# A change to a kernel

A Trainium2 kernel in raw Bass. Each change is traced through the code before it is run; then its result is given, and at the end why.

## The inputs

From the reference program:

~~~python
kernel_name = 'mk_seq_postln_d1_jaxref_r4_0fdc2e'
_drawn_inputs = setup_inputs
def setup_inputs(seed: int=0):
    np.random.seed(seed)
    _w = jnp.asarray
    def _L0_attn_setup():
        import jax, jax.numpy as jnp
        import numpy as np
        LN_EPS = 1e-05
        def _phi(x):
            return jax.nn.elu(x) + 1.0
        key = jax.random.key(seed)
        ks = jax.random.split(key, 5)
        B, N, D = (4, 2048, 256)
        s = 1.0 / np.sqrt(D)
        return {'H': jax.random.normal(ks[0], (B, N, D), dtype=jnp.float32), 'W_qkv': jax.random.normal(ks[1], (3 * D, D), dtype=jnp.float32) * s, 'b_qkv': jax.random.normal(ks[2], (3 * D,), dtype=jnp.float32) * 0.01, 'W_proj': jax.random.normal(ks[3], (D, D), dtype=jnp.float32) * s, 'b_proj': jax.random.normal(ks[4], (D,), dtype=jnp.float32) * 0.01, 'gamma': jnp.ones((D,), dtype=jnp.float32), 'beta': jnp.zeros((D,), dtype=jnp.float32)}
    _L0_attn_in = _L0_attn_setup()
    def _L0_ffn_setup():
        import jax, jax.numpy as jnp
        import numpy as np
        B, S, H = (4, 512, 256)
        E = 8
        GS = 2
        NG = E // GS
        F = int(H * 4 * (2.0 / 3.0))
        key = jax.random.key(seed)
        ks = jax.random.split(key, 7)
        sc_h = 1.0 / np.sqrt(H)
        sc_f = 1.0 / np.sqrt(F)
        return {'x': jax.random.normal(ks[0], (B, S, H), dtype=jnp.float32), 'Wr': jax.random.normal(ks[1], (H, E), dtype=jnp.float32) * sc_h, 'br': jnp.zeros((E,), dtype=jnp.float32), 'W_up': jax.random.normal(ks[2], (NG, H, F), dtype=jnp.float32) * sc_h, 'b_up': jax.random.normal(ks[3], (NG, F), dtype=jnp.float32) * 0.01, 'W_down': jax.random.normal(ks[4], (E, F, H), dtype=jnp.float32) * sc_f, 'b_down': jax.random.normal(ks[5], (E, H), dtype=jnp.float32) * 0.01}
    _L0_ffn_in = _L0_ffn_setup()
    _d = {'L0_attn_H': _L0_attn_in['H'], 'L0_attn_W_qkv': _L0_attn_in['W_qkv'], 'L0_attn_b_qkv': _L0_attn_in['b_qkv'], 'L0_attn_W_proj': _L0_attn_in['W_proj'], 'L0_attn_b_proj': _L0_attn_in['b_proj'], 'L0_attn_gamma': _L0_attn_in['gamma'], 'L0_attn_beta': _L0_attn_in['beta'], 'L0_ffn_Wr': _L0_ffn_in['Wr'], 'L0_ffn_br': _L0_ffn_in['br'], 'L0_ffn_W_up': _L0_ffn_in['W_up'], 'L0_ffn_b_up': _L0_ffn_in['b_up'], 'L0_ffn_W_down': _L0_ffn_in['W_down'], 'L0_ffn_b_down': _L0_ffn_in['b_down']}
    _x0 = _d['L0_attn_H']
    _d['L0_attn_H'] = jax.random.normal(jax.random.fold_in(jax.random.key(seed), 1), (1, 4096, 256), dtype=_x0.dtype)
    del _x0
    return _d
def setup_inputs(seed=0):
    import zlib
    import numpy as np
    out = dict(_drawn_inputs(seed))
    spreads = {'L0_attn_gamma': (1.0, 0.2), 'L0_attn_beta': (0.0, 0.1), 'L0_ffn_br': (0.0, 0.1)}
    factors = {'L0_ffn_b_up': 25.214, 'L0_ffn_b_down': 8.0}
    for name, (base, spread) in spreads.items():
        noise = np.random.default_rng([zlib.crc32(name.encode()), seed]).standard_normal(out[name].shape)
        drawn = base * np.exp(spread * noise) if base else spread * noise
        out[name] = jnp.asarray(drawn.astype(out[name].dtype))
    for name, factor in factors.items():
        out[name] = (out[name] * factor).astype(out[name].dtype)
    return out
~~~

## The kernel

This version passes the check below. Parts that the changes do not touch are left out, as marked.

~~~python
from contextlib import ExitStack
import numpy as np
import concourse.bass as bass
from concourse import mybir
P = 128
ALU = mybir.AluOpType
ACT = mybir.ActivationFunctionType
AX = mybir.AxisListType
F32 = mybir.dt.float32
BF16 = mybir.dt.bfloat16
I32 = mybir.dt.int32
N = 4096
D = 256
C = D // P
HEADS = 16
HD = D // HEADS
HH = HEADS // C
TB = 4
BLK = TB * P
NT = N // P
NB = NT // TB
E = 8
GS = 2
G = E // GS
F = int(D * 4 * (2.0 / 3.0))
FT = -(-F // P)
FR = F - (FT - 1) * P
KSEL = N // E
KT = KSEL // P
# ... lines 30 to 37 stand in the diff
LATE = E - GS
# ... lines 39 to 44 stand in the diff
C_TILE = C_FOUR + KT
C_PART = C_TILE + NT
C_HALF = C_PART + 1
# ... lines 48 to 53 left out
R_ALL = R_BR + E
PER = N // 2 // P
PARTS = 3
HALF = PER // TB
def constants():
    p = np.arange(P)
# ... lines 60 to 67 stand in the diff
    c[:, C_TILE:C_TILE + NT] = np.arange(NT)
    c[:, C_PART] = p
    c[:, C_HALF:C_HALF + 2 * TB] = -0.5
# ... lines 71 to 78 stand in the diff
            return ctx.enter_context(nc.sbuf_tensor(name, shape, dt))
        def sem(name):
            return ctx.enter_context(nc.semaphore(name))
        table = nc.dram_tensor("table", [N, ROW], F32, kind="Internal").ap()
# ... lines 83 to 89 stand in the diff
        wr_s = sb("wr_s", [P, C, E])
        bq_s = sb("bq_s", [P, C])
        bv_s = sb("bv_s", [1, D])
        bup_s = sb("bup_s", [P, G, FT])
        h_all = sb("h_all", [P, NT, HC])
        ht_all = sb("ht_all", [P, C, N])
        heads = sb("heads", [P, NT, D])
        early = heads[:].rearrange("p t d -> p (t d)")
        ht_ring = early[:, 0:2 * C * BLK].rearrange("p (a c n) -> p a c n", a=2, c=C)
        kx, kneg, kexp = (early[:, at * D:(at + 4) * D].rearrange("p (a d) -> p a d", a=2) for at in (8, 12, 16))
        key = early[:, 20 * D:28 * D].rearrange("p (a u d) -> p a u d", a=4, u=2)
# ... lines 101 to 104 left out
        qrel = sb("qrel", [P, C, BLK])
        qexp = sb("qexp", [P, C, BLK])
# ... lines 107 to 120 left out
        bp_left = sb("bp_left", [P, D])
        bp_parts = sb("bp_parts", [PARTS * 32, D], BF16)
        pick_parts = sb("pick_parts", [PARTS * 32, P], BF16)
# ... lines 124 to 158 stand in the diff
        idp = sb("idp", [P, 2 * KT])
        idx = sb("idx", [P, E, KT], I32)
        gate = sb("gate", [P, E, KT])
        wup_s = sb("wup_s", [P, C, F])
        wdn_s = sb("wdn_s", [P, FT, D])
        xg = sb("xg", [P, 2, KT, ROW])
        xgt = sb("xgt", [P, C, KSEL])
        yb = sb("yb", [P, KT, D])
        y_late = early[:, 0:KT * D].rearrange("p (j d) -> p j d", j=KT)
# ... lines 168 to 174 stand in the diff
        s_stood = sem("s_stood")
        s_keyw = sem("s_keyw")
        s_rows = sem("s_rows")
        s_wts = sem("s_wts")
# ... lines 179 to 219 left out
        s_lg = sem("s_lg")
        s_soft = sem("s_soft")
        s_exp = sem("s_exp")
# ... lines 223 to 233 stand in the diff
        s_pickmm = sem("s_pickmm")
        s_slot = sem("s_slot")
        s_spare = sem("s_spare")
        s_iotas = sem("s_iotas")
# ... lines 238 to 240 left out
        s_hot = sem("s_hot")
# ... lines 242 to 269 left out
        ident = cs[:, C_ID:C_ID + P]
        table_t = table.rearrange("(s p) c -> p s c", p=P)
# ... lines 272 to 313 left out
        def _(sp):
# ... lines 315 to 355 left out
            def store(m, u):
                stand(sp, s_x1, TB * m + (u + 1 + TB))
                tile = TB * m + u
                sp.dma_start(table_t[:, bass.ds(tile, 1), 0:D], x1[:, u:u + 1, :]).then_inc(s_x1out[u], 16)
                sp.dma_start(ysum_t[:, bass.ds(tile, 1), :], x1[:, u:u + 1, :]).then_inc(s_x1out[u], 16)
            def regroup(row, t):
                sp.dma_start(att[:, t % TB:t % TB + 1, :], heads[:, bass.ds(row, 1), :]).then_inc(s_attin[t % TB], 16)
            def move(n, t, kind):
# ... lines 364 to 366 left out
                if has_row(kind, t, 0) and not (kind in ("begin", "again") if t == 0 else kind in ("attended", "last")):
                    if t == 1 and kind in ("begin", "again"):
                        sp.wait_ge(s_att, (PER if kind == "begin" else NT) + 2)
                    stand(sp, s_turnmm, row)
                    regroup(row + 3, t + 3)
# ... lines 372 to 380 stand in the diff
                    load_up(e // GS)
                sp.wait_ge(s_dmm, KT * e)
                load_down(e)
# ... lines 384 to 386 left out
            for b in range(NB):
                tiles = slice(b * TB, (b + 1) * TB)
                sp.dma_start(h_all[:, tiles, 0:D], ysum_t[:, tiles, :]).then_inc(s_yin[b], 16)
            def store_block(b):
                tiles = slice(b * TB, (b + 1) * TB)
# ... lines 392 to 395 left out
            sp.wait_ge(s_dmm, KT * (E - 1))
# ... lines 397 to 408 left out
        def _(pe):
            def keys(i, j, kind):
                bank = j % 2
                if has(kind, j, 0):
# ... lines 413 to 415 left out
                    for u in range(2):
                        for c in range(C):
                            at = (2 * (j % 2) + u) * P
                            mm = pe.matmul(ps[:, bank, u * D:(u + 1) * D], ht_ring[:, j // 2, c, at:at + P],
                                           wqkv_s[:, c, D:2 * D], start=(c == 0), stop=(c == C - 1))
                    mm.then_inc(s_kmm, 1)
                if has(kind, j, 2):
# ... lines 423 to 429 left out
                    for u in range(2):
                        for c in range(C):
                            begins = kind == "first" and back == 0 and u == 0
                            ends_ = kind == "drain" and j == 1 and u == 1
                            mm = pe.matmul(ps[:, 2 + c, 0:HC], key[:, back % 4, u, c * P:(c + 1) * P],
# ... lines 435 to 437 left out
            def queries(n, m):
                for c in range(C):
                    mm = pe.matmul(ps[:, m, :], wqkv_s[:, c, m * P:(m + 1) * P], ht_all[:, c, bass.ds(n * BLK, BLK)],
# ... lines 441 to 454 left out
            for c in range(C):
                mm = pe.transpose(ps[0:1, 5, c * P:(c + 1) * P], kh[:, c, D:D + 1], ident)
            mm.then_inc(s_khtmm, 1)
            pe.wait_ge(s_kht, 2)
            for c in range(C):
                half = slice(c * P, (c + 1) * P)
# ... lines 461 to 463 left out
                mm = pe.matmul(ps[:, 6, half], k1row[:, half], bv_s[:, half], start=False, stop=True)
            mm.then_inc(s_kvmm, 1)
            def turn_tiles(n, t, kind):
# ... lines 467 to 470 left out
                if has_row(kind, t, 0):
# ... lines 472 to 477 left out
                    for c in range(C):
                        mm = pe.transpose(ps[:, 4, c * P:(c + 1) * P], source[:, c * P:(c + 1) * P], ident)
                    turns = 1
                if has_row(kind, t, 5):
                    pe.wait_ge(s_x1, row - 4 + TB)
                    for c in range(C):
                        mm = pe.transpose(ps[:, 4, D + c * P:D + (c + 1) * P], x1[:, (t - 5) % TB, c * P:(c + 1) * P], ident)
# ... lines 485 to 487 left out
            def tokens(n, t, kind):
                row = TB * (n - HALF) + t
                if attends(kind):
# ... lines 491 to 493 left out
                    for c in range(C):
                        mm = pe.matmul(ps[:, 2 + t % 2, c * (P + HH):(c + 1) * (P + HH)], qt[:, c, t * P:(t + 1) * P],
# ... lines 496 to 499 left out
                if has_row(kind, t, 6):
                    pe.wait_ge(s_turned, row + 1)
                    for c in range(C):
                        mm = pe.matmul(ps[:, 7, bass.ds((row - 6) * E, E)], turned[:, (t - 1) % TB, C + c, :], wr_s[:, c, :],
                                       start=(c == 0), stop=(c == C - 1))
                    mm.then_inc(s_lmm, 1)
                if has_row(kind, t, 1):
                    pe.wait_ge(s_turned, row + 1)
                    pe.wait_ge(s_zg, row)
                    bank = ps[:, 5 + (t - 1) % 2, 0:D]
                    pe.matmul(bank, pick_parts[:], bp_parts[:], start=True, stop=False)
                    for c in range(C):
                        mm = pe.matmul(bank, turned[:, (t - 1) % TB, c, :], wp_s[:, c, :], start=False, stop=(c == C - 1))
                    mm.then_inc(s_zmm, 1)
# ... lines 514 to 518 left out
                if kind == "begin" and t == 0:
                    turn_tiles(n, t, kind)
# ... lines 521 to 541 stand in the diff
                    mm = pe.matmul(ps[:, 6, 0:2 * KT], hot[:, :, s], pay[:, s].rearrange("p w k -> p (w k)"),
                                   start=(s == 0), stop=(s == NT - 1))
                mm.then_inc(s_idmm, 1)
            def turn(e):
                if e:
                    pe.wait_ge(s_gat[e % 2], 16 * KT * (e // 2 + e % 2))
                for k in range(KT):
                    if e == 0:
                        pe.wait_ge(s_first[k], 16)
                    for c in range(C):
                        mm = pe.transpose(ps[:, 2 + c, k * P:(k + 1) * P], xg[:, e % 2, k, c * P:(c + 1) * P], ident)
                mm.then_inc(s_xtmm, 1)
            def expert(e):
                last = e == E - 1
# ... lines 556 to 558 left out
                for f in range(FT):
                    width = P if f < FT - 1 else FR
                    pe.wait_ge(s_mid, e * FT + (f + 1))
                    for c in range(C):
# ... lines 563 to 569 stand in the diff
                pe.wait_ge(s_wdn, 32 * e + 32)
                for j in range(KT):
                    if last:
                        bank = (4, 5, 2, 3)[j]
                    else:
                        bank = 4 + j % 2
                    if not last or j < 2:
                        pe.wait_ge(s_y, e * KT + (j + 1))
                    for f in range(FT):
                        rows_ = P if f < FT - 1 else FR + 1
                        if j == 0:
                            pe.wait_ge(s_mid, e * FT + (f + 3))
# ... lines 582 to 590 stand in the diff
        @block.vector
        def _(dve):
            dve.memset(h_all[:, :, D:HC], 1.0).then_inc(s_ones, 1)
            dve.sem_inc(s_kx, 2)
            def keys(i, j, kind):
                if has(kind, j, 0):
# ... lines 597 to 599 left out
                    dve.tensor_tensor(kx[:, j % 2, :].rearrange("p (u d) -> p u d", u=2),
                                      ps[:, j % 2, :].rearrange("p (u d) -> p u d", u=2),
                                      rw[:, R_BK:R_BK + D].unsqueeze(1).to_broadcast([P, 2, D]), ALU.add).then_inc(s_kx, 1)
# ... lines 603 to 617 left out
            done = 1
            for part in range(1, PARTS):
                at = slice(32 * part, 32 * part + 32)
# ... lines 621 to 629 left out
            def make_q(n, half):
# ... lines 631 to 633 left out
                dve.scalar_tensor_tensor(out=qt[:, :, cols], in0=qexp[:, :, cols], scalar=1.0, in1=qrel[:, :, cols],
                                         op0=ALU.min, op1=ALU.add).then_inc(s_q, 1)
# ... lines 636 to 639 left out
            dve.wait_ge(s_wts, 16 * 9)
            for c in range(C):
                dve.tensor_scalar(kvk[:, c, P:P + HH], cs[:, C_HEAD8:C_HEAD8 + HH], kh[:, c, D:D + 1], None, ALU.mult)
# ... lines 643 to 648 left out
            dve.tensor_tensor(kvk[:, :, 0:P], ps[:, 6, 0:D].rearrange("p (c v) -> p c v", c=C),
                              cs[:, C_HEAD:C_HEAD + P].unsqueeze(1).to_broadcast([P, C, P]), ALU.mult).then_inc(s_kv, 1)
# ... lines 651 to 657 stand in the diff
                    u = (t - 3) % TB
                    dve.wait_ge(s_rs, tile - 2)
# ... lines 660 to 664 left out
                    dve.scalar_tensor_tensor(out=us[:, u, :], in0=zg[:, u, :], scalar=rstd[:, (t - 2) % TB, 0:1],
                                             in1=h_all[:, bass.ds(tile - 3, 1), 0:D].rearrange("p a d -> p (a d)"),
                                             op0=ALU.mult, op1=ALU.add).then_inc(s_us, 1)
                    dve.wait_ge(s_us, tile - 2)
                    dve.bn_stats(st[:, 1, :], us[:, u, :]).then_inc(s_st2, 1)
                if attends(kind):
                    dve.wait_ge(s_amm, TB * n + (t + 1))
                    bank = ps[:, 2 + t % 2, 0:C * (P + HH)].rearrange("p (c w) -> p c w", c=C)
                    dve.tensor_scalar(den[:, t].rearrange("p (c h) -> p c h", c=C), bank[:, :, P:P + HH], 1e-6, None,
# ... lines 674 to 687 left out
                if attends(kind):
# ... lines 689 to 691 left out
                    dve.tensor_tensor(heads[:, PER * w:PER * (w + 1), :].rearrange("p (c h) (j d) -> p c h j d", c=C, j=PER)[:, :, :, j, :].rearrange("p c h j d -> p c h (j d)"),
                                      bank[:, :, 0:P].rearrange("p c (h d) -> p c h d", h=HH),
                                      rden[:, t, :].rearrange("p (c h) -> p c h", c=C).unsqueeze(3).to_broadcast([P, C, HH, HD]),
                                      ALU.mult).then_inc(s_att, 1)
                if prefetches(kind) and t >= TB // 2:
                    make_q(n + 1, t - TB // 2)
                if has_row(kind, t, 1):
                    dve.wait_ge(s_mv, tile)
                    dve.scalar_tensor_tensor(out=zg[:, u, :], in0=z_bank, scalar=mv[:, t, 0, 0:1], in1=rw[:, R_GAMMA:R_GAMMA + D],
                                             op0=ALU.subtract, op1=ALU.mult).then_inc(s_zg, 1)
# ... lines 702 to 704 left out
            wide = [P, NT, E]
            dve.wait_ge(s_lmm, NT)
            dve.tensor_tensor(lg[:], ps[:, 7, 0:NT * E].rearrange("p (s e) -> p s e", e=E),
                              rw[:, R_BR:R_BR + E].unsqueeze(1).to_broadcast([P, NT, E]), ALU.add).then_inc(s_lg, 1)
# ... lines 709 to 788 stand in the diff
                dve.wait_ge(s_idp, e + 1)
                dve.scalar_tensor_tensor(out=idx[:, e, :], in0=idp[:, 0:KT], scalar=float(P), in1=idp[:, KT:2 * KT],
                                         op0=ALU.mult, op1=ALU.add).then_inc(s_idx, 1)
            def gates(e):
                if e == 0:
                    for j in range(KT):
                        dve.wait_ge(s_first[j], 16)
                else:
# ... lines 797 to 815 stand in the diff
                if first:
                    dve.wait_ge(s_fmv, first)
                for t in range(count):
                    dve.bn_stats(fst[:, t, :], row(t)).then_inc(s_fst, 1)
                for t in range(count):
# ... lines 821 to 825 left out
            def late_sum(e, j, out_):
                bank = (4, 5, 2, 3)[j] if e == E - 1 else 4 + j % 2
                dve.wait_ge(s_dmm, KT * e + (j + 1))
                dve.scalar_tensor_tensor(out=out_[:, j, :], in0=ps[:, bank, 0:D], scalar=gate[:, e, j:j + 1],
                                         in1=y_late[:, j, :], op0=ALU.mult, op1=ALU.add).then_inc(s_y, 1)
# ... lines 831 to 852 left out
        def _(act):
# ... lines 854 to 867 left out
            def tokens(n, t, kind):
                tile = TB * (n - HALF) + t
                first = 0 if has_row(kind, t, 0) else C
                last = 2 * C if has_row(kind, t, 5) else C
                if first < last:
                    act.wait_ge(s_turnmm, tile + 1)
                    act.copy(turned[:, t, first:last, :].rearrange("p c k -> p (c k)"), ps[:, 4, first * P:last * P]).then_inc(s_turned, 1)
                if has_row(kind, t, 4):
                    act.wait_ge(s_shift2, tile - 3)
                    act.wait_ge(s_x1out[t], 32 * (n - HALF))
                    act.activation(x1[:, t, :], us[:, t, :], ACT.Identity, bias=shift2[:, (t - 1) % TB:(t - 1) % TB + 1],
# ... lines 879 to 884 left out
            act.wait_ge(s_wts, 16 * 9)
            for m in range(C):
# ... lines 887 to 895 stand in the diff
                    act.copy(xgt[:, c, :], ps[:, 2 + c, :]).then_inc(s_xt, 1)
            def up(e, f):
                width = P if f < FT - 1 else FR
                act.wait_ge(s_umm, FT * e + (f + 1))
                act.activation(mid[0:width, f, :], ps[0:width, f % 2, :], ACT.Silu,
                               bias=bup_s[0:width, e // GS, f:f + 1]).then_inc(s_mid, 1)
            def expert(e):
                for f in range(FT):
                    up(e, f)
                turn(e + 1)
            act.sem_inc(s_mid, 2)
            turn(0)
            for e in range(LATE):
                expert(e)
            def normed(tile, out_, in_):
# ... lines 911 to 928 left out
        def _(pool):
            def tokens(n, t, kind):
                tile = TB * (n - HALF) + t
                first = 0 if has_row(kind, t, 1) else 1
                last = 2 if has_row(kind, t, 3) else 1
                if first < last:
                    if last == 2:
# ... lines 936 to 938 left out
                    pool.tensor_tensor(ve[:, t, first:last], mv[:, t, first:last, 1], cs[:, C_EPS:C_EPS + last - first],
                                       ALU.add).then_inc(s_ve, 1)
                    if last == 2:
                        pool.tensor_tensor(nm[:, t:t + 1], mv[:, t, 1, 0:1], cs[:, C_NEG:C_NEG + 1], ALU.mult).then_inc(s_nm, 1)
                    pool.wait_ge(s_ve, tile)
                    pool.tensor_tensor(rstd[:, t, first:last], ve[:, t, first:last], cs[:, C_HALF:C_HALF + last - first],
                                       ALU.pow).then_inc(s_rs, 1)
                if last == 2:
# ... lines 947 to 952 stand in the diff
                pool.wait_ge(s_khmm, pair + 1)
                pool.tensor_tensor(tiles, tiles, tiles, ALU.add).then_inc(s_x2late, 1)
                pool.wait_ge(s_x2late, 2 * (pair - NT // 2 + 4) + 1)
                pool.tensor_tensor(tiles, tiles, rw[:, R_BETA:R_BETA + D].unsqueeze(1).to_broadcast([P, 2, D]),
                                   ALU.add).then_inc(s_x2late, 1)
            pool.wait_ge(s_wts, 16 * 9)
# ... lines 959 to 965 stand in the diff
                    pool.wait_ge(s_gate, e - 1)
                pool.wait_ge(s_idx, e + 1)
                for j in range(KT):
                    pool.indirect_dma_start(out=xg[:, e % 2, j, :], out_offset=None, in_=table[:, :],
                                            in_offset=bass.IndirectOffsetOnAxis(ap=idx[:, e, j:j + 1], axis=0)).then_inc(s_gat[e % 2] if e else s_first[j], 16)
            def add_rows(e):
                pool.wait_ge(s_y, KT * e + (KT + 2))
                for j in range(KT):
                    pool.indirect_dma_start(out=ysum[:, :], out_offset=bass.IndirectOffsetOnAxis(ap=idx[:, e, j:j + 1], axis=0),
                                            in_=yb[:, j, :], in_offset=None, compute_op=ALU.add).then_inc(s_add, 16)
# ... lines 976 to 983 left out
            def factors(first, count):
                at = slice(first, first + count)
# ... lines 986 to 1023 left out
def kernel(L0_attn_H, L0_attn_W_qkv, L0_attn_b_qkv, L0_attn_W_proj, L0_attn_b_proj, L0_attn_gamma, L0_attn_beta,
# ... lines 1025 to 1032 left out
    cst, steps = constants()
# ... lines 1034 to 1056 left out
        args.append(nc.dram_tensor(name, a.shape, mybir.dt.from_np(a.dtype), kind="ExternalInput").ap())
# ... lines 1058 to 1061 left out
~~~

## The check

Each version is built for the chip and then run in the instruction-level simulator with its race detector on. The run must end, and the outputs must be finite and agree with the reference within bounds. A version can fail by a data race, a semaphore race, a deadlock, NaN or inf, wrong values, a read of memory that it has not written, or a refusal by the build. The simulator fills memory that was never written with NaN and refuses most reads of bytes that still belong to an earlier tile.

## Change 1, to the kernel above

~~~diff
--- before.py
+++ after.py
@@ -30,8 +30,8 @@
 EPS = 1e-5
 ROW = D + E
 HC = D + 2
+EH = E // 2
 CH = 2 * P
-NCH = N // CH
 BITS = 30
 RB = 2
 ROUNDS = BITS // RB
@@ -39,6 +39,14 @@
 NORMS = NT + GS * KT
 CAND = (1 << RB) - 1
 HIGH = (BITS - 16) // RB
+LANES = CAND + 2
+ABOVE = float(1 << 17)
+RB2 = 3
+ROUNDS2 = BITS // RB2
+CAND2 = (1 << RB2) - 1
+S_SIGN, S_LIMIT, S_ROUND = 0, LANES, LANES + CAND
+S_STEP2 = S_ROUND + 2 * LANES * (ROUNDS + 2)
+S_ALL = S_STEP2 + ROUNDS2 * CAND2
 C_ID, C_HEAD, C_SAME, C_BEFORE, C_IOTA = (P * i for i in range(5))
 C_HEAD8 = 5 * P
 C_FOUR = C_HEAD8 + HH
@@ -60,8 +68,10 @@
     c = np.zeros((P, C_ALL), np.float32)
     c[:, C_ID:C_ID + P] = np.eye(P)
     c[:, C_HEAD:C_HEAD + P] = p[:, None] // HD == p // HD
-    c[:, C_SAME:C_SAME + P] = p[:, None] % E == p % E
-    c[:, C_BEFORE:C_BEFORE + P] = (p[:, None] % E == p % E) & (p[:, None] < p)
+    tile = p // EH
+    order = tile % PER * 2 + tile // PER
+    c[:, C_SAME:C_SAME + P] = p[:, None] % EH == p % EH
+    c[:, C_BEFORE:C_BEFORE + P] = (p[:, None] % EH == p % EH) & (order[:, None] < order)
     c[:, C_IOTA:C_IOTA + P] = p
     c[:, C_HEAD8:C_HEAD8 + HH] = p[:, None] // HD == np.arange(HH)
     c[:, C_FOUR:C_FOUR + KT] = np.arange(KT)
@@ -71,8 +81,17 @@
     c[:, C_EPS:C_EPS + 2 * TB] = EPS
     c[:, C_NEG:C_NEG + 2 * TB] = -1.0
     c[:, C_PICK:C_PICK + P] = ((p % 32 == 0) & (p // 32 < PARTS))[:, None]
-    steps = [j << (BITS - RB * (r + 1)) for r in range(ROUNDS) for j in range(1, CAND + 1)]
-    return c, np.tile(np.array(steps, np.int32), (P, 1))
+    sign = [1.0] * (CAND + 1) + [-1.0]
+    steps = sign + [KSEL - 0.5] * (CAND - 1) + [2.0 * KSEL - N - 1.0]
+    for base, bits in ((0, BITS - 16), (1, 16)):
+        for r in range(bits // RB + 1):
+            step = 1 << (bits - RB * (r + 1)) if r < bits // RB else 0
+            start = base if r == 0 else 0
+            steps += [step * g for g in sign]
+            steps += [start + step * q for q in range(CAND + 1)] + [0.5 - start - step * CAND]
+    second = [j << (BITS - RB2 * (r + 1)) for r in range(ROUNDS2) for j in range(1, CAND2 + 1)]
+    line = np.concatenate([np.array(steps, np.float32), np.array(second, np.int32).view(np.float32)])
+    return c, np.tile(line, (P, 1))
 def build(nc, x, xt, xtq, wqkv, bq, bv, wp, rows, wr, wup, bup, wdn, cst, steps, out):
     with ExitStack() as ctx:
         def sb(name, shape, dt=F32):
@@ -83,7 +102,7 @@
         ysum = nc.dram_tensor("ysum", [N, D], F32, kind="Internal").ap()
         ps = ctx.enter_context(nc.psum_tensor("ps", [P, 8, 512], F32))
         cs = sb("cs", [P, C_ALL])
-        stp = sb("stp", [P, ROUNDS * CAND], I32)
+        stp = sb("stp", [P, S_ALL])
         rw = sb("rw", [P, R_ALL])
         wqkv_s = sb("wqkv_s", [P, C, 3 * D])
         wp_s = sb("wp_s", [P, C, D])
@@ -124,35 +143,44 @@
         lg = sb("lg", [P, NT, E])
         mx = sb("mx", [P, NT])
         sm = sb("sm", [P, NT])
-        prob = sb("prob", [P, NT, E])
-        sv = sb("sv", [P, CH])
-        cand = sb("cand", [P, CAND], I32)
-        thr = sb("thr", [P, 1 + CAND])
+        shifted = sb("shifted", [P, NT, E])
+        prob = sb("prob", [P, 2, NT, EH])
+        search = qrel[:].rearrange("p c n -> p (c n)").rearrange("p (a n) -> p a n", n=P)
+        high_i, low_i = (search[:, a, :].bitcast(I32) for a in range(2))
+        high, low, over, low_key, signs = (search[:, a, :] for a in range(2, 7))
+        junk = qexp[:].rearrange("p c n -> p (c n)").rearrange("p (a n) -> p a n", n=P)
+        cand = sb("cand", [P, LANES])
+        ahead = sb("ahead", [P, LANES])
+        kept = sb("kept", [P, CAND])
+        level = sb("level", [P, 1])
         cnt = sb("cnt", [P, CAND], BF16)
+        sv2 = sb("sv2", [P, P])
+        cand2 = sb("cand2", [P, CAND2], I32)
+        thr2 = sb("thr2", [P, 1 + CAND2])
+        cnt2 = sb("cnt2", [P, CAND2], BF16)
+        junk2 = sb("junk2", [P, CAND2, P], BF16)
         totals = sb("totals", [P, 2], BF16)
         same = sb("same", [P, P], BF16)
         before = sb("before", [P, P], BF16)
-        sv_high = sb("sv_high", [P, CH], BF16)
-        junk = sb("junk", [P, CAND, CH])
-        junk_high = junk[:].rearrange("p a n -> p (a n)")[:, 0:CAND * CH // 2].bitcast(BF16).rearrange("p (a n) -> p a n", n=CH)
-        chosen = sb("chosen", [P, CH])
-        place = sb("place", [P, CH])
-        above = sb("above", [P, CH])
-        equal = sb("equal", [P, CH])
-        nabove = sb("nabove", [P, CH])
-        nequal = sb("nequal", [P, CH])
+        chosen = sb("chosen", [P, P])
+        place = sb("place", [P, P])
+        above = sb("above", [P, P])
+        equal = sb("equal", [P, P])
+        nabove = sb("nabove", [P, P])
+        nequal = sb("nequal", [P, P])
         capped = junk[:, 0, :]
         taken = junk[:, 1, :]
         ends = sb("ends", [P, 4])
         need = sb("need", [P, 1])
-        slot_i = sb("slot_i", [P, CH], I32)
-        part_i = sb("part_i", [P, CH], I32)
+        slot_i = sb("slot_i", [P, P], I32)
+        part_i = sb("part_i", [P, P], I32)
         part_f = sb("part_f", [P, E, NT], BF16)
-        four_i = sb("four_i", [P, CH], I32)
-        four_f = sb("four_f", [P, CH])
+        four_i = sb("four_i", [P, P], I32)
+        four_f = sb("four_f", [P, E, NT])
         dead = ht_all[:].rearrange("p c n -> p (c n)")
         mid = dead[:, 0:FT * KSEL].rearrange("p (f k) -> p f k", f=FT)
         hot = dead[:, FT * KSEL:FT * KSEL + NT * P // 2].bitcast(BF16).rearrange("p (k s) -> p k s", s=NT)
+        iotas = sb("iotas", [P, P, NT], BF16)
         spare = sb("spare", [P, 1])
         eq4 = sb("eq4", [P, NT, KT])
         pay = sb("pay", [P, NT, 2, KT], BF16)
@@ -168,7 +196,6 @@
         y_last = early[:, 6 * KT * D:7 * KT * D].rearrange("p (j d) -> p j d", j=KT)
         o_late = early[:, KT * D:3 * KT * D].rearrange("p (k j d) -> p k j d", k=GS, j=KT)
         stats = early[:, 3 * KT * D:4 * KT * D]
-        iotas = early[:, 4 * KT * D:4 * KT * D + P * NT // 2].bitcast(BF16).rearrange("p (k s) -> p k s", s=NT)
         fst = stats[:, 0:TB * 6].rearrange("p (t s) -> p t s", t=TB)
         fmv = stats[:, 32:32 + 2 * NORMS].rearrange("p (t s) -> p t s", s=2)
         fve, frs, fmr, fnm = (stats[:, at:at + NORMS] for at in range(32 + 2 * NORMS, 32 + 6 * NORMS, NORMS))
@@ -223,11 +250,20 @@
         s_prob = sem("s_prob")
         s_probout = sem("s_probout")
         s_svmm = sem("s_svmm")
-        s_thr = sem("s_thr")
-        s_kept = sem("s_kept")
+        s_high = sem("s_high")
+        s_low = sem("s_low")
+        s_key_low = sem("s_key_low")
         s_cand = sem("s_cand")
-        s_high = sem("s_high")
+        s_ahead = sem("s_ahead")
+        s_level = sem("s_level")
         s_cnt = sem("s_cnt")
+        s_sign = sem("s_sign")
+        s_sv2 = sem("s_sv2")
+        s_thr2 = sem("s_thr2")
+        s_cand2 = sem("s_cand2")
+        s_cnt2 = sem("s_cnt2")
+        s_tot2 = sem("s_tot2")
+        s_kept2 = sem("s_kept2")
         s_tot = sem("s_tot")
         s_sel = sem("s_sel")
         s_pick = sem("s_pick")
@@ -372,9 +408,10 @@
             for t in range(TB):
                 sp.sem_inc(s_x1out[t], 32)
             tile_steps(sp, move)
-            sp.wait_ge(s_prob, 1)
-            with nc.allow_non_contiguous_dma(reason="eight probabilities a token"):
-                sp.dma_start(table_t[:, :, D:ROW], prob[:]).then_inc(s_probout, 16)
+            for h in range(2):
+                sp.wait_ge(s_prob, h + 1)
+                with nc.allow_non_contiguous_dma(reason="four probabilities a token"):
+                    sp.dma_start(table_t[:, :, D + EH * h:D + EH * (h + 1)], prob[:, h]).then_inc(s_probout, 16)
             for e in range(1, E - 1):
                 if e % GS == 0:
                     sp.wait_ge(s_umm, FT * e)
@@ -521,21 +558,26 @@
             pe.wait_ge(s_kv, 1)
             pe.wait_ge(s_parts, 8)
             tile_steps(pe, tokens)
-            pe.wait_ge(s_prob, 1)
             for h in range(2):
-                mm = pe.transpose(ps[:, 0, h * P:(h + 1) * P], prob[:, h * NCH:(h + 1) * NCH, :].rearrange("p i e -> p (i e)"), ident)
-            mm.then_inc(s_svmm, 1)
-            with pe.Fori(0, ROUNDS // 5) as turn:
-                for k in range(5):
-                    pe.wait_ge(s_cnt, 5 * turn + (k + 1))
-                    pe.matmul(ps[:, 1, 0:CAND], same[:], cnt[:], start=True, stop=True).then_inc(s_tot, 1)
-            pe.wait_ge(s_sel, 1)
-            pe.matmul(ps[:, 1, 0:1], same[:], totals[:, 0:1], start=True, stop=True)
-            pe.matmul(ps[:, 1, 1:3], before[:], totals[:], start=True, stop=True).then_inc(s_tot, 1)
-            pe.wait_ge(s_pick, 11)
-            for h in range(2):
-                mm = pe.transpose(ps[:, 0, h * P:(h + 1) * P], place[:, h * P:(h + 1) * P], ident)
-            mm.then_inc(s_pickmm, 1)
+                pe.wait_ge(s_prob, h + 1)
+                pe.transpose(ps[:, 7 * h, 0:P], prob[:, h].rearrange("p s e -> p (s e)"), ident).then_inc(s_svmm, 1)
+            for r in range(ROUNDS):
+                pe.wait_ge(s_cnt, r + 1)
+                pe.wait_ge(s_sign, r + 1)
+                pe.matmul(ps[:, 1, 0:CAND], same[:], cnt[:], start=True, stop=True).then_inc(s_tot, 1)
+            def totals_of(h):
+                pe.wait_ge(s_sel, h + 1)
+                bank = 7 if h else 1
+                pe.matmul(ps[:, bank, 0:1], same[:], totals[:, 0:1], start=True, stop=True)
+                pe.matmul(ps[:, bank, 1:3], before[:], totals[:], start=True, stop=True).then_inc(s_tot, 1)
+            def places_of(h):
+                pe.wait_ge(s_pick, 11 * h + 11)
+                pe.transpose(ps[:, 7 if h else 0, CH:CH + P], place[:], ident).then_inc(s_pickmm, 1)
+            def count_second(r):
+                pe.wait_ge(s_cnt2, r + 1)
+                pe.matmul(ps[:, 7, 0:CAND2], same[:], cnt2[:], start=True, stop=True).then_inc(s_tot2, 1)
+            totals_of(0)
+            places_of(0)
             def lists(e):
                 pe.wait_ge(s_hot, e + 1)
                 for s in range(NT):
@@ -563,7 +605,13 @@
                         mm = pe.matmul(ps[0:width, f % 2, :], wup_s[:, c, f * P:f * P + width], xgt[:, c, :],
                                        start=(c == 0), stop=(c == C - 1))
                     mm.then_inc(s_umm, 1)
-                if e + 2 < E:
+                    if e < 2 and f in (3, FT - 1):
+                        count_second(2 + 4 * e + f // 4)
+                    if e == 2 and f == 1:
+                        totals_of(1)
+                    if e == 2 and f == 3:
+                        places_of(1)
+                if e + 2 < E and e != 2:
                     lists(e + 2)
                 if not last:
                     turn(e + 1)
@@ -582,9 +630,15 @@
                         mm = pe.matmul(ps[:, bank, 0:D], mid[0:rows_, f, j * P:(j + 1) * P], wdn_s[0:rows_, f, :],
                                        start=(f == 0), stop=(f == FT - 1))
                     mm.then_inc(s_dmm, 1)
+                    if e < 2 and j % 2:
+                        count_second(4 + 4 * e + j // 2)
+                    if e == 2 and j == 0:
+                        lists(4)
             lists(0)
+            for r in range(2):
+                count_second(r)
+            turn(0)
             lists(1)
-            turn(0)
             pe.wait_ge(s_midone, 1)
             for e in range(E):
                 expert(e)
@@ -651,7 +705,7 @@
             dve.tensor_copy(pick_parts[:], cs[0:PARTS * 32, C_PICK:C_PICK + P]).then_inc(s_parts, 1)
             dve.tensor_copy(same[:], cs[:, C_SAME:C_SAME + P])
             dve.tensor_copy(before[:], cs[:, C_BEFORE:C_BEFORE + P])
-            dve.memset(thr[:], 0.0).then_inc(s_thr, 1)
+            dve.memset(thr2[:], 0.0).then_inc(s_thr2, 1)
             def tokens(n, t, kind):
                 tile = TB * (n - HALF) + t
                 if has_row(kind, t, 3):
@@ -709,80 +763,123 @@
             dve.wait_ge(s_lg, 1)
             dve.tensor_reduce(mx[:], lg[:], AX.X, ALU.max).then_inc(s_soft, 1)
             dve.wait_ge(s_soft, 1)
-            dve.tensor_tensor(prob[:], lg[:], mx[:].unsqueeze(2).to_broadcast(wide), ALU.subtract).then_inc(s_soft, 1)
+            dve.tensor_tensor(shifted[:], lg[:], mx[:].unsqueeze(2).to_broadcast(wide), ALU.subtract).then_inc(s_soft, 1)
             dve.memset(mid[0:64, FT - 1, :], 1.0).then_inc(s_midone, 1)
             dve.wait_ge(s_exp, 1)
             dve.tensor_reduce(sm[:], lg[:], AX.X, ALU.add).then_inc(s_soft, 1)
             dve.wait_ge(s_soft, 3)
             dve.reciprocal(mx[:], sm[:]).then_inc(s_soft, 1)
             dve.wait_ge(s_soft, 4)
-            dve.tensor_tensor(prob[:], lg[:], mx[:].unsqueeze(2).to_broadcast(wide), ALU.mult).then_inc(s_prob, 1)
+            for h in range(2):
+                dve.tensor_tensor(prob[:, h], lg[:, :, EH * h:EH * (h + 1)], mx[:].unsqueeze(2).to_broadcast([P, NT, EH]),
+                                  ALU.mult).then_inc(s_prob, 1)
             dve.wait_ge(s_svmm, 1)
-            dve.tensor_copy(sv[:], ps[:, 0, 0:CH]).then_inc(s_high, 1)
+            bits = ps[:, 0, 0:P].bitcast(I32)
+            dve.tensor_scalar(high_i, bits, 16, None, ALU.arith_shift_right).then_inc(s_high, 1)
             dve.wait_ge(s_high, 1)
-            dve.tensor_copy(sv_high[:], sv[:].bitcast(BF16).rearrange("p (n h) -> p n h", h=2)[:, :, 1]).then_inc(s_cand, 1)
-            def search(r, values, out_):
-                dve.wait_ge(s_thr, r + 1)
-                dve.tensor_tensor(cand[:], thr[:, 0:1].bitcast(I32).to_broadcast([P, CAND]), stp[:, bass.ds(r * CAND, CAND)],
-                                  ALU.bitwise_or).then_inc(s_cand, 1)
-                dve.wait_ge(s_cand, r + 2)
-                for q in range(CAND):
-                    last = dve.tensor_scalar(out_[:, q, :], values, cand[:, q:q + 1].bitcast(F32), 0.0, ALU.is_ge, ALU.add,
+            dve.tensor_copy(high, high_i).then_inc(s_high, 1)
+            dve.wait_ge(s_high, 2)
+            def count(r, values, at):
+                for q in range(CAND - 1):
+                    last = dve.tensor_scalar(junk[:, q, :], values, at[:, 1 + q:2 + q], 0.0, ALU.is_ge, ALU.add,
                                              accum_out=cnt[:, q:q + 1])
                 last.then_inc(s_cnt, 1)
+            def step_on(r, line, at):
+                now = S_ROUND + 2 * LANES * line
+                dve.scalar_tensor_tensor(out=ahead[:], in0=stp[:, S_SIGN:S_SIGN + LANES], scalar=at[:, 0:1],
+                                         in1=stp[:, now + 3 * LANES:now + 4 * LANES], op0=ALU.mult, op1=ALU.add).then_inc(s_ahead, 1)
                 dve.wait_ge(s_tot, r + 1)
-                dve.scalar_tensor_tensor(out=thr[:, 1:1 + CAND], in0=ps[:, 1, 0:CAND], scalar=KSEL - 0.5,
-                                         in1=cand[:].bitcast(F32), op0=ALU.is_ge, op1=ALU.mult).then_inc(s_kept, 1)
-                dve.wait_ge(s_kept, r + 1)
-                dve.tensor_reduce(thr[:, 0:1], thr[:], AX.X, ALU.max).then_inc(s_thr, 1)
+                dve.scalar_tensor_tensor(out=kept[:], in0=ps[:, 1, 0:CAND], scalar=1.0, in1=stp[:, S_LIMIT:S_LIMIT + CAND],
+                                         op0=ALU.mult, op1=ALU.is_ge, accum_out=level[:]).then_inc(s_level, 1)
+                dve.wait_ge(s_ahead, r + 1)
+                dve.wait_ge(s_level, r + 1)
+                dve.scalar_tensor_tensor(out=cand[:], in0=stp[:, now:now + LANES], scalar=level[:, 0:1], in1=ahead[:],
+                                         op0=ALU.mult, op1=ALU.add).then_inc(s_cand, 1)
+                dve.wait_ge(s_cand, r + 1)
+            def start_of(line):
+                now = S_ROUND + 2 * LANES * line + LANES
+                return stp[:, now:now + LANES]
             for r in range(HIGH):
-                search(r, sv_high[:], junk_high)
-            with dve.Fori(0, (ROUNDS - HIGH) // 4) as turn:
-                for k in range(4):
-                    search(4 * turn + (k + HIGH), sv[:], junk)
-            dve.wait_ge(s_thr, ROUNDS + 1)
-            dve.tensor_scalar(above[:], sv[:], thr[:, 0:1], 0.0, ALU.is_gt, ALU.add, accum_out=totals[:, 0:1]).then_inc(s_pick, 1)
-            dve.tensor_scalar(equal[:], sv[:], thr[:, 0:1], 0.0, ALU.is_equal, ALU.add, accum_out=totals[:, 1:2]).then_inc(s_sel, 1)
-            dve.wait_ge(s_pick, 1)
-            dve.tensor_tensor_scan(nabove[:], above[:], above[:], 0.0, ALU.add, ALU.max).then_inc(s_pick, 1)
-            dve.wait_ge(s_sel, 1)
-            dve.tensor_tensor_scan(nequal[:], equal[:], equal[:], 0.0, ALU.add, ALU.max).then_inc(s_pick, 1)
-            dve.wait_ge(s_tot, ROUNDS + 1)
-            dve.tensor_copy(ends[:, 0:3], ps[:, 1, 0:3]).then_inc(s_pick, 1)
-            dve.wait_ge(s_pick, 4)
-            dve.tensor_scalar(ends[:, 3:4], ends[:, 0:1], -1.0, float(KSEL), ALU.mult, ALU.add).then_inc(s_pick, 1)
-            dve.wait_ge(s_pick, 5)
-            dve.tensor_tensor(need[:], ends[:, 3:4], ends[:, 2:3], ALU.subtract).then_inc(s_pick, 1)
-            dve.tensor_scalar(capped, nequal[:], ends[:, 2:3], ends[:, 3:4], ALU.add, ALU.min).then_inc(s_pick, 1)
-            dve.wait_ge(s_pick, 6)
-            dve.scalar_tensor_tensor(out=taken, in0=nequal[:], scalar=need[:, 0:1], in1=equal[:],
-                                     op0=ALU.is_le, op1=ALU.mult).then_inc(s_pick, 1)
-            dve.wait_ge(s_pick, 7)
-            dve.scalar_tensor_tensor(out=place[:], in0=nabove[:], scalar=ends[:, 1:2], in1=capped,
-                                     op0=ALU.add, op1=ALU.add).then_inc(s_pick, 1)
-            dve.wait_ge(s_pick, 8)
-            dve.tensor_tensor(chosen[:], taken, above[:], ALU.add).then_inc(s_pick, 1)
-            dve.wait_ge(s_pick, 10)
-            dve.tensor_tensor(place[:], place[:], chosen[:], ALU.mult).then_inc(s_pick, 1)
-            dve.wait_ge(s_pickmm, 1)
-            dve.tensor_scalar(slot_i[:], ps[:, 0, 0:CH], -1.0, None, ALU.add).then_inc(s_slot, 1)
-            dve.wait_ge(s_slot, 1)
-            dve.tensor_scalar(part_i[:], slot_i[:], KT.bit_length() - 1, None, ALU.arith_shift_right).then_inc(s_slot, 1)
-            dve.tensor_scalar(four_i[:], slot_i[:], KT - 1, None, ALU.bitwise_and).then_inc(s_slot, 1)
-            dve.wait_ge(s_slot, 3)
-            dve.tensor_copy(part_f[:], part_i[:].rearrange("p (s e) -> p e s", e=E)).then_inc(s_slot, 1)
-            dve.tensor_copy(four_f[:], four_i[:]).then_inc(s_slot, 1)
-            dve.wait_ge(s_slot, 5)
+                at = cand[:] if r else start_of(0)
+                count(r, high, at)
+                if r == 0:
+                    dve.tensor_scalar(low_i, bits, 65535, None, ALU.bitwise_and).then_inc(s_low, 1)
+                if r == 1:
+                    dve.wait_ge(s_low, 1)
+                    dve.tensor_scalar(low, low_i, 1.0, None, ALU.add).then_inc(s_low, 1)
+                step_on(r, r, at)
+            dve.tensor_scalar(over, high, cand[:, 0:1], ABOVE, ALU.is_gt, ALU.mult).then_inc(s_key_low, 1)
+            dve.wait_ge(s_low, 2)
+            dve.scalar_tensor_tensor(out=low_key, in0=high, scalar=cand[:, 0:1], in1=low,
+                                     op0=ALU.is_equal, op1=ALU.mult).then_inc(s_key_low, 1)
+            dve.wait_ge(s_key_low, 2)
+            dve.tensor_tensor(low_key, low_key, over, ALU.add).then_inc(s_key_low, 1)
+            dve.wait_ge(s_key_low, 3)
+            for r in range(HIGH, ROUNDS):
+                at = cand[:] if r > HIGH else start_of(HIGH + 1)
+                count(r, low_key, at)
+                step_on(r, r + 1, at)
+            def choose(h, values, level_):
+                done, bank = 11 * h, 7 if h else 1
+                dve.tensor_scalar(above[:], values, level_, 0.0, ALU.is_gt, ALU.add, accum_out=totals[:, 0:1]).then_inc(s_pick, 1)
+                dve.tensor_scalar(equal[:], values, level_, 0.0, ALU.is_equal, ALU.add, accum_out=totals[:, 1:2]).then_inc(s_sel, 1)
+                dve.wait_ge(s_pick, done + 1)
+                dve.tensor_tensor_scan(nabove[:], above[:], above[:], 0.0, ALU.add, ALU.max).then_inc(s_pick, 1)
+                dve.wait_ge(s_sel, h + 1)
+                dve.tensor_tensor_scan(nequal[:], equal[:], equal[:], 0.0, ALU.add, ALU.max).then_inc(s_pick, 1)
+                dve.wait_ge(s_tot, ROUNDS + h + 1)
+                dve.tensor_copy(ends[:, 0:3], ps[:, bank, 0:3]).then_inc(s_pick, 1)
+                dve.wait_ge(s_pick, done + 4)
+                dve.tensor_scalar(ends[:, 3:4], ends[:, 0:1], -1.0, float(KSEL), ALU.mult, ALU.add).then_inc(s_pick, 1)
+                dve.wait_ge(s_pick, done + 5)
+                dve.tensor_tensor(need[:], ends[:, 3:4], ends[:, 2:3], ALU.subtract).then_inc(s_pick, 1)
+                dve.tensor_scalar(capped, nequal[:], ends[:, 2:3], ends[:, 3:4], ALU.add, ALU.min).then_inc(s_pick, 1)
+                dve.wait_ge(s_pick, done + 6)
+                dve.scalar_tensor_tensor(out=taken, in0=nequal[:], scalar=need[:, 0:1], in1=equal[:],
+                                         op0=ALU.is_le, op1=ALU.mult).then_inc(s_pick, 1)
+                dve.wait_ge(s_pick, done + 7)
+                dve.scalar_tensor_tensor(out=place[:], in0=nabove[:], scalar=ends[:, 1:2], in1=capped,
+                                         op0=ALU.add, op1=ALU.add).then_inc(s_pick, 1)
+                dve.wait_ge(s_pick, done + 8)
+                dve.tensor_tensor(chosen[:], taken, above[:], ALU.add).then_inc(s_pick, 1)
+                dve.wait_ge(s_pick, done + 10)
+                dve.tensor_tensor(place[:], place[:], chosen[:], ALU.mult).then_inc(s_pick, 1)
+                done, bank, half = 5 * h, 7 if h else 0, slice(EH * h, EH * (h + 1))
+                dve.wait_ge(s_pickmm, h + 1)
+                dve.tensor_scalar(slot_i[:], ps[:, bank, CH:CH + P], -1.0, None, ALU.add).then_inc(s_slot, 1)
+                dve.wait_ge(s_slot, done + 1)
+                dve.tensor_scalar(part_i[:], slot_i[:], KT.bit_length() - 1, None, ALU.arith_shift_right).then_inc(s_slot, 1)
+                dve.tensor_scalar(four_i[:], slot_i[:], KT - 1, None, ALU.bitwise_and).then_inc(s_slot, 1)
+                dve.wait_ge(s_slot, done + 3)
+                dve.tensor_copy(part_f[:, half, :], part_i[:].rearrange("p (s e) -> p e s", e=EH)).then_inc(s_slot, 1)
+                dve.tensor_copy(four_f[:, half, :], four_i[:].rearrange("p (s e) -> p e s", e=EH)).then_inc(s_slot, 1)
+                dve.wait_ge(s_slot, done + 5)
+            choose(0, low_key, cand[:, 0:1])
+            def guess(r):
+                dve.wait_ge(s_thr2, r + 1)
+                at = S_STEP2 + r * CAND2
+                dve.tensor_tensor(cand2[:], thr2[:, 0:1].bitcast(I32).to_broadcast([P, CAND2]), stp[:, at:at + CAND2].bitcast(I32),
+                                  ALU.bitwise_or).then_inc(s_cand2, 1)
+                dve.wait_ge(s_cand2, r + 1)
+                for q in range(CAND2):
+                    last = dve.tensor_scalar(junk2[:, q, :], sv2[:], cand2[:, q:q + 1].bitcast(F32), 0.0, ALU.is_ge, ALU.add,
+                                             accum_out=cnt2[:, q:q + 1])
+                last.then_inc(s_cnt2, 1)
+            def settle(r):
+                dve.wait_ge(s_tot2, r + 1)
+                dve.scalar_tensor_tensor(out=thr2[:, 1:1 + CAND2], in0=ps[:, 7, 0:CAND2], scalar=KSEL - 0.5,
+                                         in1=cand2[:].bitcast(F32), op0=ALU.is_ge, op1=ALU.mult).then_inc(s_kept2, 1)
+                dve.wait_ge(s_kept2, r + 1)
+                dve.tensor_reduce(thr2[:, 0:1], thr2[:], AX.X, ALU.max).then_inc(s_thr2, 1)
             def spread(e):
                 shape = [P, NT, KT]
                 part = part_f[:, e:e + 1, :]
-                four = four_f[:].rearrange("p (s e) -> p s e", e=E)[:, :, e:e + 1]
-                dve.tensor_tensor(eq4[:], four.to_broadcast(shape),
+                dve.tensor_tensor(eq4[:], four_f[:, e, :].unsqueeze(2).to_broadcast(shape),
                                   cs[:, C_FOUR:C_FOUR + KT].unsqueeze(1).to_broadcast(shape), ALU.is_equal).then_inc(s_eq4, 1)
                 dve.wait_ge(s_eq4, e + 1)
                 dve.tensor_tensor(pay[:, :, 0, :], eq4[:], cs[:, C_TILE:C_TILE + NT].unsqueeze(2).to_broadcast(shape), ALU.mult)
                 dve.tensor_scalar(pay[:, :, 1, :], eq4[:], cs[:, C_PART:C_PART + 1], None, ALU.mult)
-                dve.tensor_tensor(hot, part.to_broadcast([P, P, NT]), iotas, ALU.is_equal).then_inc(s_hot, 1)
+                dve.tensor_tensor(hot, part.to_broadcast([P, P, NT]), iotas[:], ALU.is_equal).then_inc(s_hot, 1)
             def numbers(e):
                 dve.wait_ge(s_idmm, e + 1)
                 dve.tensor_copy(idp[:], ps[:, 6, 0:2 * KT]).then_inc(s_idp, 1)
@@ -797,19 +894,42 @@
                     dve.wait_ge(s_gat[e % 2], 16 * KT * (e // 2 + e % 2))
                 dve.tensor_copy(gate[:, e, :].unsqueeze(2), xg[:, e % 2, :, D + e:D + e + 1]).then_inc(s_gate, 1)
             def expert(e):
-                spread(e + 2)
-                numbers(e + 2)
-                gates(e + 1)
+                if e == 2:
+                    dve.wait_ge(s_thr2, ROUNDS2 + 1)
+                    choose(1, sv2[:], thr2[:, 0:1])
+                    gates(e + 1)
+                    spread(e + 2)
+                else:
+                    spread(e + 2)
+                    if e < 2:
+                        for r in range(2 + 4 * e, 4 + 4 * e):
+                            guess(r)
+                            settle(r)
+                    numbers(e + 2)
+                    gates(e + 1)
                 dve.wait_ge(s_ybfree, e + 2)
                 for j in range(KT):
+                    if e < 2 and j % 2:
+                        guess(4 + 4 * e + j // 2)
                     dve.wait_ge(s_dmm, KT * e + (j + 1))
                     dve.tensor_scalar(yb[:, j, :], ps[:, 4 + j % 2, 0:D], gate[:, e, j:j + 1], None, ALU.mult).then_inc(s_y, 1)
+                    if e == 2 and j == 0:
+                        numbers(e + 2)
+                    if e < 2 and j % 2:
+                        settle(4 + 4 * e + j // 2)
             dve.sem_inc(s_y, 2)
             dve.wait_ge(s_iotas, 1)
-            for e in range(2):
-                spread(e)
-                numbers(e)
+            spread(0)
+            numbers(0)
+            dve.wait_ge(s_svmm, 2)
+            dve.tensor_copy(sv2[:], ps[:, 7, 0:P]).then_inc(s_sv2, 1)
+            dve.wait_ge(s_sv2, 1)
+            for r in range(2):
+                guess(r)
+                settle(r)
+            spread(1)
             gates(0)
+            numbers(1)
             for e in range(LATE):
                 expert(e)
             def moments(first, row, count):
@@ -887,9 +1007,23 @@
                 queries(0, m)
             tile_steps(act, tokens)
             act.wait_ge(s_soft, 2)
-            act.activation(lg[:], prob[:], ACT.Exp).then_inc(s_exp, 1)
-            act.copy(iotas, cs[:, C_IOTA:C_IOTA + P].unsqueeze(2).to_broadcast([P, P, NT])).then_inc(s_iotas, 1)
+            act.activation(lg[:], shifted[:], ACT.Exp).then_inc(s_exp, 1)
             act.activation(spare[:], cs[:, C_PART:C_PART + 1], ACT.Silu).then_inc(s_spare, 1)
+            for r in range(ROUNDS):
+                if r in (0, HIGH):
+                    now = S_ROUND + 2 * LANES * (0 if r == 0 else HIGH + 1) + LANES
+                    at = stp[:, now:now + LANES]
+                else:
+                    at = cand[:]
+                if r == 0:
+                    act.wait_ge(s_high, 2)
+                elif r == HIGH:
+                    act.wait_ge(s_key_low, 3)
+                else:
+                    act.wait_ge(s_cand, r)
+                with nc.allow_low_precision(reason="even whole numbers to 256"):
+                    act.activation(signs, high if r < HIGH else low_key, ACT.Sign, bias=at[:, LANES - 1:LANES],
+                                   accum_out=cnt[:, CAND - 1:CAND]).then_inc(s_sign, 1)
             def turn(e):
                 act.wait_ge(s_xtmm, e + 1)
                 for c in range(C):
@@ -947,6 +1081,8 @@
                     pool.wait_ge(s_nm, tile - 2)
                     pool.wait_ge(s_rs, tile)
                     pool.tensor_tensor(shift2[:, t:t + 1], nm[:, t:t + 1], rstd[:, t, 1:2], ALU.mult).then_inc(s_shift2, 1)
+            pool.wait_ge(s_wts, 16 * 9)
+            pool.tensor_copy(iotas[:], cs[:, C_IOTA:C_IOTA + P].unsqueeze(2).to_broadcast([P, P, NT])).then_inc(s_iotas, 1)
             pool.wait_ge(s_rows, 16)
             for pair in range(NT // 2 - 4, NT // 2):
                 tiles = h_all[:, 2 * pair:2 * pair + 2, 0:D]
@@ -959,7 +1095,7 @@
             tile_steps(pool, tokens)
             for t in range(TB):
                 pool.wait_ge(s_x1out[t], 32 * NB + 32)
-            pool.wait_ge(s_probout, 16)
+            pool.wait_ge(s_probout, 32)
             def gather(e):
                 if e >= 2:
                     pool.wait_ge(s_xtmm, e - 1)
~~~

### Trace

1. Hunks in order.
 - Constants: `LANES`=5, `CAND`=3, `ROUNDS`=15, `HIGH`=7, `ROUNDS2`=10, `CAND2`=7; `S_*` offsets; `NCH` goes.
 - `constants()`: `C_SAME`/`C_BEFORE` modulo `EH`=4; a float step table plus an int tail.
 - Buffers: `stp` F32; `prob` [P,2,NT,EH]; `shifted`; views of `qrel` and `qexp`; second-search tiles; own `iotas`.
 - Semaphores: two go, eleven come.
 - SP: two probability stores, `s_probout` 32.
 - PE: per-half transposes (banks 0, 7), unrolled rounds (bank 1), `totals_of`, `places_of`, `count_second` (bank 7), `lists(4)` moved.
 - DVE: float search, `choose`, `guess`/`settle`, a new expert order.
 - ACT: Sign counts into `cnt[:, 2]`. Pool: writes `iotas` early.

2. Table lengths. Sign 5 and limits 3 give `S_ROUND`=8. Lines: 14//2+1=8 and 16//2+1=9, so 17 lines of 10 end at 178=`S_STEP2`; 70 ints end at 248=`S_ALL`. The largest read in `step_on` is line 15: now=158, up to now+20=178. In bounds. The int tail is moved as bytes and bitcast back to I32 in `guess`; its largest entry, 7<<27, is a finite float.

3. Round arithmetic. Line 0 starts [0, s, 2s, 3s, 0.5-3s], s=4096. DVE counts lanes 1 and 2; ACT sums Sign(value + 0.5 - lane 3), giving 2c-128 per partition, 2c-4096 over the 32 rows of an expert. Limit 2*512-4096-1=-3073 means c >= 511.5, matching the other two limits. `level` is the number passed; `ahead` = sign*base + next start, `cand` = step*sign*level + ahead, so lane 0 becomes base+level*s and lane 4 stays 0.5 minus the new lane 3. Line 7 has step 0, so after r=6 `cand[:,0]` is the exact high part. r=7 uses line 8, start 1; r=14 uses line 15 and reads line 16, step 0. All are whole numbers or halves below 2^18, exact in fp32. The sums in BF16 are at most 128, exact.

4. Low key. `low_key` is 131072 for a larger high part, `low_i+1` for an equal one, 0 below. Threshold base 1 always passes, since at least 512 have high >= H. The range is 1..65536. The order of keys equals the order of probabilities among those that matter, so `choose(0, low_key, cand[:, 0:1])` picks the exact set, ties included.

5. Is `order` consistent with the earlier tie order? Earlier rows held tile i with columns h*128+p, so order was (i, h, p). Now `tile % PER * 2 + tile // PER` with PER=16 gives the same. `before[k, m]` has k on rows, as lhsT needs. `place` is transposed to [p, (s e)] and split with e=EH, into experts 4h..4h+3. Agrees.

6. Do ACT and DVE race in a round? `signs` and `cnt[:,2:3]` are ACT's; `cnt[:,0:2]` is DVE's: different bytes. PE waits `s_cnt` r+1 and `s_sign` r+1. ACT at r waits `s_cand` r (r=0: `s_high` 2; r=7: `s_key_low` 3), and `s_cand` r follows `s_tot` r, so PE has finished with `cnt`. `cand` is rewritten only after `s_tot` r+1, which followed ACT's read by `s_sign`. `ahead` and `level` are both waited on before use; their rewrite follows a wait on `s_cand`. No pair is left unordered.

7. Aliases. `qrel` and `qexp` are last read by DVE in `make_q`, before the logits; DVE writes the views later, behind its `s_amm` waits, which PE raises after waiting for `s_q`, and ACT writes `signs` only after `s_high` 2. `capped`/`taken` are `junk` rows 0 and 1, used by DVE alone after the counts. `high_i` is written by the shift, `low_i` at r=0, `low` at r=1 after `s_low` 1. Every read view has a writer.

8. PSUM. Bank 0 columns 0:128 hold bits, read through r=0; `places_of(0)` writes 256:384 after `s_pick` 11. Expert 0 reuses bank 0 only after `lists(0)`, which waits `s_hot` 1, later than the slot read. Bank 7: the logits were read before `prob`; `sv2` is copied before `s_cnt2` 1 can rise, so `count_second` overwrites nothing needed; `settle` reads after `s_tot2`. Totals use `s_tot` 16 then 17, and `places_of(1)` waits `s_pick` 22, after the `ends` copy. The Trainium skill calls same-bank access by two engines a collision, and each is ordered here.

9. Second search counts. DVE: r=0,1 up front; e=0: 2,3, then 4 at j=1 and 5 at j=3; e=1: 6,7,8,9. PE: 0,1; f=3 gives 2+4e, f=5 gives 3+4e; j=1 gives 4+4e, j=3 gives 5+4e. Same order. `s_thr2` reaches 1+10=11=`ROUNDS2 + 1`.

10. Deadlock at the start? DVE: spread(0), numbers(0), rounds 0-1, spread(1), gates(0), numbers(1). PE: lists(0), counts 0-1, turn(0), lists(1). turn(0) needs gather(0), which needs `s_idx` 1 and `s_probout` 32; both are already available. spread(1) rewrites `hot` after `s_idmm` 1. It closes.

11. Deadlock in expert 0? settle(2) waits for PE at f=3; the printed up loop there needs ACT's `s_mid`, not DVE. At j=1 DVE runs guess(4), waits `s_dmm` 2 (raised before count 4), writes y, settles. PE j=2 and j=3 need `s_y` 3 and 4; `s_y` 4 precedes settle(4). No cycle.

12. Expert 2: choose(1) needs `totals_of(1)` at f=1 and `places_of(1)` at f=3; PE reaches both through ACT. gates(3) needs gather(3), whose `s_idx` 4 came in expert 1. spread(4) raises `s_hot` 5 before the y loop; PE runs `lists(4)` after down j=0; numbers(4) follows y j=0. The new dependency is that `s_idx` 5 now follows `dve.wait_ge(s_ybfree, 4)`. If Pool frees `yb` from expert 1 only after issuing gather(4), there is a cycle. Those Pool lines are left out; if `add_rows` waits for its own adds and then frees before the next gather, there is none. This stays open, without evidence for failure.

13. `iotas` on Pool: SBUF to SBUF, `cs` covered by `s_wts`, as for Pool's other constants; `s_iotas` gates the first spread. Space: about +12.4 KB added (`iotas` 8192, `junk2` 1792, `shifted` 1024, `stp` 812, `sv2` 512, small), about 9.2 KB removed, net near 3.2 KB; the total cannot be formed. Semaphores grow by 9.

14. Builder legality. The ACT accumulator into BF16 is inside `allow_low_precision`; DVE's BF16 counts keep the form already used. `accum_out` on `scalar_tensor_tensor` is new in the printed lines; a sum is what the arithmetic needs, and the Trainium skill does not state its fold. The int shift and mask read PSUM, which the skill allows VectorE at any dtype.

15. Forecast: no fault is established. The riskiest new access is ACT's write of `cnt[:, 2:3]` beside DVE's lanes, closed by `pe.wait_ge(s_sign, r + 1)`. The residual risks are the unseen Pool order of step 12 and the accumulator form of step 14. A pass is the expected result.

Verdict before the run: it passes the check (chance of passing: 80 in 100).

### Result

The version passed the check. It also gave the right result on a Trainium2 chip.

## Why change 1 passed

A near version failed with a data race:

~~~text
PsumBankConflict: PSUM bank conflict (core 0): DVE READ(ps) and the earlier PE WRITE(ps) both use PSUM bank 0, partitions 0-31, and nothing orders them: the earlier instruction is PE instruction #526 and engine DVE is only synchronized with PE instructions through #525.
Prior Instruction I-1367 :  PE Matmult wait:S[s_prob]>=2 out=[dt.float32@ps_set+128:[[4096, 128], [1, 128]]] in=[dt.float32@cs_set:[[837, 128], [1, 128]], dt.float32@prob_set+128:[[256, 128], [1, 128]]] start_tensor_calc=True stop_tensor_calc=True is_transpose=True tile_size=(128, 128) tile_position=(0, 0)  update:S[s_svmm]++1
[cut]
~~~

From that version to this one:

~~~diff
--- before.py
+++ after.py
@@ -561,5 +561,5 @@
             for h in range(2):
                 pe.wait_ge(s_prob, h + 1)
-                pe.transpose(ps[:, 0, h * P:(h + 1) * P], prob[:, h].rearrange("p s e -> p (s e)"), ident).then_inc(s_svmm, 1)
+                pe.transpose(ps[:, 7 * h, 0:P], prob[:, h].rearrange("p s e -> p (s e)"), ident).then_inc(s_svmm, 1)
             for r in range(ROUNDS):
                 pe.wait_ge(s_cnt, r + 1)
@@ -923,5 +923,5 @@
             numbers(0)
             dve.wait_ge(s_svmm, 2)
-            dve.tensor_copy(sv2[:], ps[:, 0, P:CH]).then_inc(s_sv2, 1)
+            dve.tensor_copy(sv2[:], ps[:, 7, 0:P]).then_inc(s_sv2, 1)
             dve.wait_ge(s_sv2, 1)
             for r in range(2):
~~~

The place most easily broken is the pair of probability transposes on PE. They now signal separately, `.then_inc(s_svmm, 1)` each, so DVE starts the first search after `dve.wait_ge(s_svmm, 1)` while the second transpose may still be running.

In this version `ps[:, 7 * h, 0:P]` puts half 0 in bank 0 and half 1 in bank 7. DVE reads `bits` from bank 0 while PE writes bank 7, and `sv2` is read from bank 7 only after `dve.wait_ge(s_svmm, 2)`.

The near version wrote both halves to bank 0, at `h * P`. Its message names that pair: the PE transpose waiting `S[s_prob]>=2`, output at `ps_set+128`, against a DVE read of bank 0, with DVE synchronized only through PE #525, the one before #526. The columns are disjoint; the bank is not. The DVE read is likely the shift or the mask of `bits`; the printed part of the message does not show that instruction.

The rule is in the PSUM skill page and in the message: two engines on one bank and quadrant need an order, whatever the columns. Before the change one increment followed both transposes, so DVE's wait covered both.

Bank 7 is free by then: the logits are read from it before `s_lg`, ahead of `s_prob`.

The trace in hindsight. The forecast was right. Step 8 decided it: half 0 in bank 0, half 1 in bank 7, but it never set the read of `bits` after `s_svmm` 1 against the second transpose, the pair the near version broke. Step 14 named ACT's accumulator and the one on `scalar_tensor_tensor`; the pass settles that the build and simulator accept them. Step 12 rested on left-out Pool lines; the run ended, so the feared cycle is absent. Step 13's space total could not be formed and the build settles it.

Step 13's counts hold: the diff removes two semaphores (`s_thr`, `s_kept`), moves `s_high`, and adds `s_low`, `s_key_low`, `s_ahead`, `s_level`, `s_sign` and six ending in 2, eleven, so 9 net. The printed shapes give 12450 bytes added and 9232 removed per partition: `sv` 1024, `sv_high` 512, `junk` 3072, `thr` 16, and 512 from each of the nine tiles cut from `CH` to `P` columns.

To carry over. When one completion signal over several PE writes is split so that a reader starts after the first, check that the later writes go to another PSUM bank or quadrant than the one being read, or are ordered after the read; disjoint columns of one bank are not enough.
